# A change to a kernel

A Trainium2 kernel in raw Bass. Each change is traced through the code before it is run; then its result is given, and at the end why.

## The inputs

The reference program's inputs, by name, type and shape:

~~~text
x: float32 [8, 64, 256, 256]
L0_conv_mlp1_w: float32 [192, 64]
L0_conv_mlp1_b: float32 [192]
L0_conv_mlp2_w: float32 [64, 64]
L0_conv_mlp2_b: float32 [64]
L0_conv_sa1_w: float32 [64, 64]
L0_conv_sa2_w: float32 [128, 64]
L0_conv_bn_gamma: float32 [64]
L0_conv_bn_beta: float32 [64]
L1_conv_w1_real: float32 [64, 64, 32, 32]
L1_conv_w1_imag: float32 [64, 64, 32, 32]
L1_conv_w2_real: float32 [64, 64, 32, 32]
L1_conv_w2_imag: float32 [64, 64, 32, 32]
~~~

## The kernel

This version passes the check below. Parts that the changes do not touch are left out, as marked.

~~~python
from contextlib import ExitStack
import concourse.bass as bass
from concourse import mybir
import numpy as np
F32 = mybir.dt.float32
ACT = mybir.ActivationFunctionType
ALU = mybir.AluOpType
AX_X = mybir.AxisListType.X
P = 128
B, C, H, W = 8, 64, 256, 256
M1, M2 = 32, 32
NPIX = H * W
EPS = 1e-5
HALF = H // 2
NS = 4
DIRS = ((0, 1, 2, 3), (2, 3, 0, 1))
TR = 16
# ... lines 18 to 24 stand in the diff
NP = (NM + 1) // 2
KX = 2 * M1
CG = 8
NG = C // CG
RK = KX * M2
OFF = {}
def constants():
    parts = []
    def put(name, a):
        a = np.asarray(a, np.float64)
        full = np.zeros((P, a.shape[1]))
        full[: a.shape[0]] = a
        OFF[name] = (sum(q.shape[1] for q in parts), a.shape[1])
        parts.append(full)
    p = np.arange(P)
    c = p % C
    put("ident", np.eye(P))
    put("group", 0.25 * (c[:, None] // 2 == c[None, :] // 2))
    put("chan", 0.5 * (c[:, None] == c[None, :]))
    put("halfones", np.full((P, P), 0.5))
    put("ones", np.ones((P, P)))
    dmask = np.zeros((P, NS))
    for branch in range(2):
        for q in range(4):
            dmask[branch * C + q * 16: branch * C + (q + 1) * 16, DIRS[branch][q]] = 1
# ... lines 50 to 53 left out
    th = 2 * np.pi / H
    row = np.arange(H)
    frow = np.zeros((P, 2, C))
    for par in range(2):
        k = np.arange(par, NM, 2)
        a = th * np.outer(np.arange(P), k)
        frow[:, par, :len(k)] = np.cos(a)
        frow[:, par, NP:NP + len(k)] = np.sin(a)
    put("frow", frow.reshape(P, -1))
    col = np.arange(W)
    a = 2 * np.pi / W * np.outer(col, np.arange(M2))
# ... lines 65 to 73 left out
    ac = 2 * np.pi / W * np.outer(np.arange(M2), col)
# ... lines 75 to 78 left out
def program(nc, x, w1m, b1m, w2m, b2m, sa1, sa2, gamma, beta, wr1, wi1, wr2, wi2, const, out):
    top = ExitStack()
    with top:
        def sem(name):
            return top.enter_context(nc.semaphore(name))
        x1 = nc.dram_tensor("x1_scratch", (B, C, H, W), F32, kind="Internal").ap()
# ... lines 85 to 87 left out
        x_rows = x.rearrange("b c h w -> (b c) h w")
# ... lines 89 to 91 left out
        psum = top.enter_context(nc.psum_tensor("psum", [P, 4096], F32))
        def bank(n, cols=512, parts=P, first=0):
            return psum[first:first + parts, n * 512:n * 512 + cols]
        def sb(ctx, name, shape):
            return ctx.enter_context(nc.sbuf_tensor(name, shape, F32))
        def table(ctx, names):
            t = sb(ctx, "tab_" + "_".join(names), [P, sum(OFF[n][1] for n in names)])
            at, got = 0, {}
            for n in names:
                o, k = OFF[n]
                got[n] = (t[:, at:at + k], const[:, o:o + k])
                at += k
            return got
        params = sb(top, "params", [P, B + 1, 4])
        wall = sb(top, "wall", [P, B + 1, P])
        sums = sb(top, "sums", [P, B * 2 * NT])
        sqs = sb(top, "sqs", [P, B * 2 * NT])
        norm2 = sb(top, "norm2", [P, 2, B])
        means = sb(top, "means", [P, B])
        ph = ExitStack()
        with ph:
            XT = [sb(ph, f"stat_x{i}", [P, TR * W]) for i in range(2)]
# ... lines 114 to 117 left out
            junk = sb(ph, "junk", [P, W])
# ... lines 119 to 136 left out
            at = sb(ph, "at", [C, B])
# ... lines 138 to 144 left out
            s_x = [sem(f"stat_loaded{i}") for i in range(2)]
            stat_dve, stat_act = sem("stat_dve_done"), sem("stat_act_done")
            edge_order = sem("edge_order")
            weights = sem("weights_loaded")
            with nc.Block() as block:
                @block.sync
                def _(sp):
                    with sp.Fori(0, B) as b:
                        for t in range(NT):
                            sp.wait_ge(stat_dve, b * NT + t + 1)
                            sp.wait_ge(stat_act, b * NT + t + 1)
                            for s in range(2):
                                r0 = (s * HALF + t * TR) * W
                                sp.dma_start(XT[t % 2][s * C:(s + 1) * C, :],
                                             x_bc[bass.ds(b * C, C), r0:r0 + TR * W]
# ... lines 160 to 178 left out
                def _(act):
                    act.sem_inc(stat_act, 2)
                    act.sem_inc(edge_order, 1)
                    with act.Fori(0, B) as b:
                        k = 0
                        for t in range(NT):
                            act.wait_ge(s_x[t % 2], b * (NT // 2 * 32) + (t // 2 + 1) * 32)
                            xt = XT[t % 2][:, :].rearrange("p (r w) -> p r w", w=W)
                            todo = [(xt[:, :, 0], ecol, b * (NT * 2) + t * 2, TR),
                                    (xt[:, :, W - 1], ecol, b * (NT * 2) + t * 2 + 1, TR)]
                            if t == 0:
                                todo.append((xt[:, 0, :], erow, b * 2, W))
                            if t == NT - 1:
                                todo.append((xt[:, TR - 1, :], erow, b * 2 + 1, W))
                            for src, dst, idx, width in todo:
                                act.wait_ge(edge_order, b * (NT * 2 + 2) + k + 1)
                                act.activation(junk[:, 0:width], src, ACT.Copy,
                                               accum_out=dst[:, bass.ds(idx, 1)]).then_inc(edge_order, 1)
                                k += 1
                            act.wait_ge(edge_order, b * (NT * 2 + 2) + k + 1)
                            act.sem_inc(stat_act, 1)
                @block.vector
                def _(dve):
                    dve.sem_inc(stat_dve, 2)
                    with dve.Fori(0, B) as b:
                        for t in range(NT):
                            dve.wait_ge(s_x[t % 2], b * (NT // 2 * 32) + (t // 2 + 1) * 32)
                            for q in range(8):
                                last = nc.vector.bn_stats(stats[:, bass.ds(b * (NT * 48) + (t * 8 + q) * 6, 6)],
                                                          XT[t % 2][:, q * 512:(q + 1) * 512])
                            last.then_inc(stat_dve, 1)
# ... lines 210 to 222 left out
            prep = sem("prep")
# ... lines 224 to 226 left out
            with nc.Block() as block:
                @block.tensor
                def _(pe):
# ... lines 230 to 241 left out
                    nc.tensor.matmul(psum[:, 3584:3585], chan, col[:, 4:5], start=True, stop=True)
                    nc.tensor.matmul(psum[:, 3585:3586], halfones, col[:, 6:7], start=True,
                                     stop=True).then_inc(prep, 1)
                    pe.wait_ge(prep, at_("pooled"))
                    for q in range(4):
                        j = slice(q * 16, q * 16 + 16)
                        k = slice(C + q * 16, C + q * 16 + 16)
                        o = psum[0:B, j]
# ... lines 250 to 252 left out
                        last = nc.tensor.matmul(o, npix[0:1, :], b1r[:, k], start=False, stop=True)
                    last.then_inc(prep, 1)
# ... lines 255 to 271 left out
                    for b in range(B):
                        last = nc.tensor.matmul(psum[:, b * 256:(b + 1) * 256],
# ... lines 274 to 276 left out
                    last.then_inc(prep, 1)
# ... lines 278 to 288 left out
                def _(dve):
# ... lines 290 to 298 left out
                    v.scalar_tensor_tensor(out=sm[:, 1, :], in0=bank(4, B), scalar=-1.0, in1=sm[:, 0, :], op0=ALU.mult, op1=ALU.add).then_inc(prep, 1)
# ... lines 300 to 302 left out
                    v.tensor_tensor(sm[:, 3, :], sm[:, 2, :], var, ALU.add).then_inc(prep, 1)
                    dve.wait_ge(prep, at_("veps"))
                    v.tensor_scalar(sm[:, 4, :], bank(5, B), EPS, None, ALU.add).then_inc(prep, 1)
# ... lines 306 to 316 left out
                    v.scalar_tensor_tensor(out=sm[:, 20, :], in0=erow[:, 1::2], scalar=rowsel[:, 1:2], in1=sm[:, 19, :], op0=ALU.mult, op1=ALU.add).then_inc(prep, 1)
# ... lines 318 to 336 left out
                    v.tensor_tensor(sm[:, 28, :], sm[:, 26, :], sm[:, 27, :], ALU.add).then_inc(prep, 1)
# ... lines 338 to 344 left out
                    v.tensor_scalar(col[:, 2:3], psum[:, 3584:3585], 1.0 / B, EPS, ALU.mult, ALU.add).then_inc(prep, 1)
# ... lines 346 to 348 left out
                    v.reciprocal(col[:, 7:8], psum[:, 3585:3586]).then_inc(prep, 1)
# ... lines 350 to 372 left out
                    for d, (edge, sg) in enumerate(((23, 2.0), (23, -2.0), (22, 2.0), (22, -2.0))):
                        last = v.scalar_tensor_tensor(out=td[:, d, :], in0=sm[:, edge, :], scalar=sg,
                                                      in1=sm[:, 31, :], op0=ALU.mult, op1=ALU.add)
                    last.then_inc(prep, 1)
                    dve.wait_ge(prep, at_("pool_copy"))
                    v.tensor_copy(asb[:, :], psum[0:B, 0:C]).then_inc(prep, 1)
# ... lines 379 to 388 left out
                    v.tensor_tensor(soft[:, 0, :], soft[:, 3, :], soft[:, 4, :], ALU.add).then_inc(prep, 1)
# ... lines 390 to 397 left out
                    v.tensor_scalar(sm[:, 13, :], bank(1, B), b1c[:, :], None, ALU.add).then_inc(prep, 1)
                    dve.wait_ge(prep, at_("zb"))
                    v.tensor_tensor(sm[:, 14, :], sm[:, 13, :], bart[:, :], ALU.mult).then_inc(prep, 1)
                    dve.wait_ge(prep, at_("mask"))
                    v.tensor_tensor(mb[:, :, :], bart[:, :].unsqueeze(2).to_broadcast([P, B, NS]),
                                    dmask.unsqueeze(1).to_broadcast([P, B, NS]), ALU.mult).then_inc(prep, 1)
                    dve.wait_ge(prep, at_("w2s"))
                    v.tensor_tensor(w2s[:, :, :], bank(2).rearrange('p (b c) -> p b c', b=B),
                                    w2t[:, 0, :].unsqueeze(1).to_broadcast([P, B, C]), ALU.mult).then_inc(prep, 1)
                    dve.wait_ge(prep, at_("cb"))
                    v.tensor_scalar(sm[:, 15, :], bank(3, B), vec[:, 0:1], None, ALU.add).then_inc(prep, 1)
                    dve.wait_ge(prep, at_("cbr"))
                    v.tensor_tensor(params[:, 0:B, 3], sm[:, 15, :], r, ALU.mult).then_inc(prep, 1)
                    dve.wait_ge(prep, at_("rhs"))
                    for b in range(B):
                        last = v.tensor_tensor(rhs[:, b, :, :], w2s[:, b, :].unsqueeze(1).to_broadcast([P, NS, C]),
                                               mb[:, b, :].unsqueeze(2).to_broadcast([P, NS, C]), ALU.mult)
                    last.then_inc(prep, 1)
                    dve.wait_ge(prep, at_("wall"))
                    mats = psum[:, 0:B * 256].rearrange("p (b d o) -> p b d o", b=B, d=NS)
                    for b in range(B):
                        for half, slot, d in LAYOUT:
                            h = slice(half * C, (half + 1) * C)
                            v.tensor_scalar(wall[h, b, slot * C:(slot + 1) * C], mats[h, b, d, :],
# ... lines 422 to 428 stand in the diff
            SQ = sb(ph, "square", [P, SC])
# ... lines 430 to 537 stand in the diff
                        nc.vector.tensor_copy(wcur[j][:, :], wall[:, bass.ds(b, 1), :].rearrange("p a k -> p (a k)"))
                        nc.vector.tensor_copy(pcur[j][:, 0:4], params[:, bass.ds(b, 1), :].rearrange("p a k -> p (a k)"))
# ... lines 540 to 573 stand in the diff
            sv = sb(ph, "norm2_values", [P, 10, B])
            n2_tab, n2 = sem("norm2_table"), sem("norm2_steps")
            with nc.Block() as block:
                @block.sync
                def _(sp):
                    sp.dma_start(*T["group"]).then_inc(n2_tab, 16)
                @block.tensor
                def _(pe):
                    pe.wait_ge(n2_tab, 16)
                    pe.wait_ge(n2, 2)
                    nc.tensor.matmul(bank(0, 2 * B), T["group"][0], sv[:, 2:4, :].rearrange("p a b -> p (a b)"),
                                     start=True, stop=True).then_inc(n2, 1)
                @block.scalar
                def _(act):
                    act.wait_ge(n2, 6)
                    nc.scalar.activation(sv[:, 7, :], sv[:, 6, :], ACT.Sqrt).then_inc(n2, 1)
                @block.vector
                def _(dve):
                    v = nc.vector
                    inv = 1.0 / (HALF * W)
                    v.reduce_sum(sv[:, 0, :], sums[:, :].rearrange("p (b n) -> p b n", b=B), axis=AX_X)
                    v.reduce_sum(sv[:, 1, :], sqs[:, :].rearrange("p (b n) -> p b n", b=B), axis=AX_X).then_inc(n2, 1)
                    dve.wait_ge(n2, 1)
                    v.scalar_tensor_tensor(out=sv[:, 2, :], in0=sv[:, 0, :], scalar=inv, in1=params[:, 0:B, 2],
# ... lines 598 to 601 left out
                    v.tensor_tensor(sv[:, 9, :], params[:, 0:B, 2], bank(0, B), ALU.add).then_inc(n2, 1)
# ... lines 603 to 605 left out
                    v.scalar_tensor_tensor(out=sv[:, 6, :], in0=bank(0, 2 * B)[:, B:], scalar=EPS, in1=sv[:, 5, :],
                                           op0=ALU.add, op1=ALU.subtract).then_inc(n2, 1)
# ... lines 608 to 612 left out
        ph = ExitStack()
        with ph:
# ... lines 615 to 618 left out
            XW = [sb(ph, f"fwd_x{i}", [P, 2, CG, W]) for i in range(2)]
            ED = [[sb(ph, f"fwd_{n}{i}", [P, CG, W]) for n in ("sum", "diff")] for i in range(2)]
            RS = [sb(ph, f"fwd_rows{i}", [P, 512]) for i in range(2)]
            A = [sb(ph, f"fwd_cols{i}", [P, 2, 4 * NP, C]) for i in range(2)]
            XB = sb(ph, "fwd_modes", [C, 3, KX, M2])
            ncur = [sb(ph, f"ncur{i}", [P, 2]) for i in range(2)]
            tab, loaded = sem("fwd_tables"), [sem(f"fwd_loaded{i}") for i in range(2)]
            sum_done, diff_done = sem("fwd_sum"), sem("fwd_diff")
            row_done, row_out, tr_done, tr_out = (sem("fwd_" + n) for n in ("row", "row_out", "tr", "tr_out"))
            col_done, col_act, col_dve = (sem("fwd_" + n) for n in ("col", "col_act", "col_dve"))
            cur, neg_done, modes_stored, modes_free = (sem("fwd_" + n) for n in ("cur", "neg", "stored", "free"))
            NR = C // 2
            with nc.Block() as block:
                @block.sync
                def _(sp):
                    for n in ("ident", "frow", "fcol"):
                        sp.dma_start(*T[n]).then_inc(tab, 16)
                    with sp.Fori(0, B // 2) as i:
                        for j in range(2):
                            for g in range(NG):
                                G0 = j * NG + g
                                sp.wait_ge(sum_done, i * (2 * NG) + G0 + 1)
                                sp.wait_ge(diff_done, i * (2 * NG) + G0 + 1)
                                for a in range(2):
                                    sp.dma_start(XW[g % 2][:, a, :, :],
                                                 x1_rows[a * P:(a + 1) * P, bass.ds((i * 2 + j) * C + g * CG, CG), :]
                                                 ).then_inc(loaded[g % 2], 16)
                @block.tensor
                def _(pe):
                    pe.sem_inc(row_done, 8)
                    pe.sem_inc(tr_done, 2)
                    pe.sem_inc(col_done, 10)
                    pe.wait_ge(tab, 48)
                    with pe.Fori(0, B // 2) as i:
                        def rows(n):
# ... lines 654 to 658 left out
                            for par in range(2):
                                last = nc.tensor.matmul(bank(n % 2, 512, C, par * C), frow[:, par, :],
                                                        ED[G0 % 2][par][:, 2 * cp:2 * cp + 2, :],
                                                        start=True, stop=True)
                            last.then_inc(row_done, 1)
                        def transposes(n):
                            pe.wait_ge(row_out, i * (2 * NR) + 2 + n + 1)
                            pe.wait_ge(tr_out, i * (2 * NR) + n + 1)
                            for q in range(4):
                                at = (2 + n % 2) * 512 + q * P
                                last = nc.tensor.transpose(psum[:, at:at + P], RS[n % 2][:, q * P:(q + 1) * P], ident)
                            last.then_inc(tr_done, 1)
                        for j in range(2):
# ... lines 672 to 677 left out
                            for m in range(5):
# ... lines 679 to 683 left out
                                for p in range(4 * m, min(4 * m + 4, 17)):
                                    wide = 2 if p < 16 else 1
                                    o = psum[0:wide * C, (4 + m % 4) * 512 + p % 4 * P:(4 + m % 4) * 512 + (p % 4 + 1) * P]
                                    for q in range(4):
                                        a, k = q // 2, q % 2
                                        mode = k * 2 * NP + 2 * p
                                        last = nc.tensor.matmul(
                                            o, A[j][:, a, mode:mode + wide, :].rearrange("p m c -> p (m c)"),
                                            fcol[:, a, k, :], start=(q == 0), stop=(q == 3))
                                last.then_inc(col_done, 1)
                def col_copies(m):
                    if m == 4:
                        return [(0, 0, 1, 1, 63)]
                    got = []
                    for par in range(2):
                        k = 8 * m + par
                        got.append((par, 0, 4, 0, k))
                        if k == 0:
                            got.append((par, 1, 3, 1, 31 + 2))
                        else:
                            got.append((par, 0, 4, 1, 31 + k))
                    return got
                def col_views(m, par, first, count, sign, pos):
                    src = psum[par * C:(par + 1) * C, (4 + m % 4) * 512:(5 + m % 4) * 512] \
                        .rearrange("p (s g r k) -> p s g r k", s=4, g=2, r=2)[:, first:first + count, sign, :, :]
                    dst = XB[:, 0:2, pos:pos + 2 * count - 1:2, :].rearrange("p r s k -> p s r k")
                    return dst, src
                @block.scalar
                def _(act):
                    act.sem_inc(row_out, 2)
                    act.sem_inc(col_act, 1)
                    with act.Fori(0, B // 2) as i:
                        for j in range(2):
# ... lines 717 to 722 left out
                            for m in (0, 2):
                                act.wait_ge(col_done, i * 10 + j * 5 + 10 + m + 1)
                                for par, first, count, sign, pos in col_copies(m):
                                    dst, src = col_views(m, par, first, count, sign, pos)
                                    last = nc.scalar.activation(dst, src, ACT.Copy,
                                                                scale=ncur[j][par * C:(par + 1) * C, 0:1])
                                last.then_inc(col_act, 1)
                @block.vector
                def _(dve):
                    dve.sem_inc(tr_out, 2)
                    dve.sem_inc(col_dve, 1)
                    dve.sem_inc(sum_done, 2)
                    with dve.Fori(0, B // 2) as i:
                        def sums_of(G0):
                            dve.wait_ge(loaded[G0 % 2], i * (NG * 32) + (G0 // 2 + 1) * 32)
                            dve.wait_ge(row_done, i * (2 * NR) + 4 * G0 + 4)
                            nc.vector.tensor_tensor(ED[G0 % 2][0][:, :, :], XW[G0 % 2][:, 0, :, :],
                                                    XW[G0 % 2][:, 1, :, :], ALU.add).then_inc(sum_done, 1)
                        sums_of(0)
                        for j in range(2):
                            dve.wait_ge(col_done, i * 10 + j * 5 + 5)
                            dve.wait_ge(col_act, i * 4 + 1)
                            nc.vector.tensor_copy(ncur[j][:, :], norm2[:, :, bass.ds(i * 2 + j, 1)]
                                                  .rearrange("p a b -> p (a b)")).then_inc(cur, 1)
                            for n in range(j * NR, (j + 1) * NR):
# ... lines 748 to 752 left out
                                dst = A[j][:, :, :, c0:c0 + 2].rearrange("p a m c -> p c a m")
                                for par in range(2):
                                    last = nc.vector.tensor_copy(dst[:, :, :, par::2],
                                                                 src[:, :, :, par * C:par * C + 2 * NP])
                                last.then_inc(tr_out, 1)
                            dve.wait_ge(cur, i * 2 + j + 1)
                            dve.wait_ge(modes_free, i * 2 + j + 1)
                            for m in (1, 3, 4):
                                dve.wait_ge(col_done, i * 10 + j * 5 + 10 + m + 1)
                                for par, first, count, sign, pos in col_copies(m):
                                    dst, src = col_views(m, par, first, count, sign, pos)
                                    last = nc.vector.tensor_scalar(dst, src, ncur[j][par * C:(par + 1) * C, 0:1],
                                                                   None, ALU.mult)
                                last.then_inc(col_dve, 1)
                            dve.wait_ge(col_act, i * 4 + j * 2 + 3)
                            dve.wait_ge(col_dve, i * 6 + j * 3 + 4)
                            nc.vector.tensor_tensor(XB[:, 0, 0, 0:1], XB[:, 0, 0, 0:1], ncur[j][0:C, 1:2], ALU.add)
# ... lines 770 to 772 left out
                def _(pool):
                    pool.sem_inc(modes_free, 1)
                    pool.sem_inc(diff_done, 2)
                    with pool.Fori(0, B // 2) as i:
                        def diffs_of(G0):
                            pool.wait_ge(loaded[G0 % 2], i * (NG * 32) + (G0 // 2 + 1) * 32)
# ... lines 779 to 781 left out
                        for j in range(2):
# ... lines 783 to 786 left out
                            for p0, r, q, w in ((0, 0, 0, 2), (C, 0, 2, 1), (C, 1, 0, 1)):
                                pool.dma_start(
                                    xd[p0:p0 + C, bass.ds(b, 1), r:r + w, :, :].rearrange("p b r k m -> p (b r k m)"),
                                    XB[:, q:q + w, :, :].rearrange("p r k m -> p (r k m)")).then_inc(modes_stored, 16)
                            pool.wait_ge(modes_stored, i * 96 + j * 48 + 48)
                            pool.sem_inc(modes_free, 1)
                    pool.wait_ge(modes_stored, B * 48)
        ph = ExitStack()
        with ph:
# ... lines 796 to 798 left out
            loaded = [sem(f"mode_loaded{i}") for i in range(2)]
            stored = [sem(f"mode_stored{i}") for i in range(2)]
            mixed, out_act, out_dve, zero = sem("mode_mixed"), sem("mode_out_act"), sem("mode_out_dve"), sem("mode_zero")
            views = [[a.rearrange("i o x y -> i o (x y)") for a in pair] for pair in ((wr1, wi1), (wr2, wi2))]
            xm = xd.rearrange("p b r k m -> p (b r) (k m)")
            with nc.Block() as block:
                @block.sync
                def _(sp):
                    for s in range(2):
                        with sp.Fori(0, 4) as i:
                            for j in range(2):
                                sp.wait_ge(mixed, (i * 2 + j) + 8 * s + 1)
                                cw = i * 2 + j
                                for q in range(2):
                                    sp.dma_start(WT[j][q * C:(q + 1) * C, :, :],
                                                 views[s][q][:, :, bass.ds(cw * P, P)]).then_inc(loaded[j], 16)
                                pos = cw * P if s == 0 else cw * (-P) + (KX - 4) * M2
                                sp.dma_start(XM[j][:, :, :], xm[:, :, bass.ds(pos, P)]).then_inc(loaded[j], 16)
                @block.tensor
                def _(pe):
                    pe.sem_inc(mixed, 2)
                    pe.wait_ge(zero, 1)
                    for s in range(2):
                        with pe.Fori(0, 4) as i:
                            for j in range(2):
                                pe.wait_ge(loaded[j], i * 48 + 48 * (4 * s + 1))
                                pe.wait_ge(out_act, i * 2 + j + 8 * s + 1)
                                pe.wait_ge(out_dve, i * 2 + j + 8 * s + 1)
                                for ky in range(M2):
                                    for k in range(4):
                                        kx = k if s == 0 else 3 - k
                                        at = j * 2048 + ky * C
                                        last = nc.tensor.matmul(psum[32 * k:32 * k + 2 * B, at:at + C],
                                                                XM[j][:, :, kx * M2 + ky],
                                                                WT[j][:, :, k * M2 + ky], start=True, stop=True)
                                last.then_inc(mixed, 1)
                @block.scalar
                def _(act):
                    act.sem_inc(out_act, 2)
                    for j in range(2):
                        act.sem_inc(stored[j], 16)
                    for s in range(2):
                        with act.Fori(0, 4) as i:
                            for j in range(2):
                                act.wait_ge(mixed, i * 2 + j + 8 * s + 3)
                                act.wait_ge(stored[j], i * 64 + 256 * s + 16)
                                nc.scalar.activation(YS[j][:, 0:1024], psum[:, j * 2048:j * 2048 + 1024],
# ... lines 846 to 848 left out
                                for k in range(4):
                                    act.dma_start(yd[:, bass.ds((i * 2 + j) * 4 + 32 * s + k, 1), :, :]
                                                  .rearrange("q k m c -> q (k m c)"),
                                                  YS[j][32 * k:32 * k + 2 * B, :]).then_inc(stored[j], 16)
                    for j in range(2):
                        act.wait_ge(stored[j], 8 * 64 + 16)
                @block.vector
                def _(dve):
                    dve.sem_inc(out_dve, 2)
                    nc.vector.memset(psum[:, :], 0.0).then_inc(zero, 1)
                    for s in range(2):
                        with dve.Fori(0, 4) as i:
                            for j in range(2):
                                dve.wait_ge(mixed, i * 2 + j + 8 * s + 3)
                                dve.wait_ge(stored[j], i * 64 + 256 * s + 16)
                                nc.vector.tensor_copy(YS[j][:, 1024:2048], psum[:, j * 2048 + 1024:j * 2048 + 2048]
                                                      ).then_inc(out_dve, 1)
        ph = ExitStack()
        with ph:
            T = table(ph, ["irow", "icol", "sign"])
            irow, icol, sign = (T[n][0] for n in ("irow", "icol", "sign"))
            NX = 4
            XW = [sb(ph, f"inv_x{i}", [P, 2, CG, W]) for i in range(NX)]
# ... lines 872 to 874 left out
            TS = [sb(ph, f"inv_t{i}", [P, W]) for i in range(2)]
            tab, y_loaded = sem("inv_tables"), sem("inv_y_loaded")
            loaded = [sem(f"inv_loaded{i}") for i in range(NX)]
            stored = [sem(f"inv_stored{i}") for i in range(NX)]
            x_free = sem("inv_x_free")
            y_ready, row_done, row_out, col_done, added = (sem("inv_" + n) for n in ("y", "row", "row_out", "col", "added"))
            NR = C // 2
            out_rows_ = out_rows
            with nc.Block() as block:
                @block.sync
                def _(sp):
                    for n in ("irow", "icol", "sign"):
                        sp.dma_start(*T[n]).then_inc(tab, 16)
                    with sp.Fori(0, B // 2) as i:
                        for j in range(2):
                            b = i * 2 + j
                            sp.wait_ge(y_ready, b + 1)
# ... lines 892 to 897 left out
                            for g in range(NG):
                                G0 = j * NG + g
                                sp.wait_ge(x_free, i * (2 * NG) + G0 + 1)
                                for a in range(2):
                                    sp.dma_start(XW[g % NX][:, a, :, :],
                                                 x1_rows[a * P:(a + 1) * P, bass.ds(b * C + g * CG, CG), :]
                                                 ).then_inc(loaded[g % NX], 16)
                @block.tensor
                def _(pe):
                    pe.sem_inc(row_done, 2 * NR)
                    pe.sem_inc(col_done, 2)
                    pe.wait_ge(tab, 48)
                    with pe.Fori(0, B // 2) as i:
# ... lines 911 to 918 left out
                        def cols(n):
                            pe.wait_ge(row_out, i * (2 * NR) + 2 + n + 1)
                            pe.wait_ge(added, i * (2 * NR) + n + 1)
                            for a in range(2):
                                last = nc.tensor.matmul(bank(n % 2 * 2 + a), TS[n % 2][:, a * P:(a + 1) * P], icol,
                                                        start=True, stop=True)
                            last.then_inc(col_done, 1)
# ... lines 926 to 931 left out
                def _(act):
                    act.sem_inc(row_out, 2)
                    act.sem_inc(y_ready, 1)
                    act.wait_ge(tab, 48)
                    with act.Fori(0, B // 2) as i:
                        for j in range(2):
# ... lines 938 to 940 left out
                            nc.scalar.activation(YY[j][:, :, 1, :], YB[:, :, :].rearrange("p k c -> p c k"), ACT.Copy,
                                                 scale=sign[:, 0:1]).then_inc(y_ready, 1)
                            for n in range(j * NR, (j + 1) * NR):
                                act.wait_ge(row_done, i * (2 * NR) + 2 * NR + n + 1)
                                act.wait_ge(col_done, i * (2 * NR) + n + 1)
                                nc.scalar.activation(TS[n % 2][:, :], bank(6 + n % 2, W), ACT.Copy).then_inc(row_out, 1)
                @block.vector
                def _(dve):
                    dve.sem_inc(added, 2)
                    with dve.Fori(0, B // 2) as i:
                        for n in range(2 * NR):
                            G0, cp = n // 4, n % 4
                            xw = XW[G0 % NX][:, :, 2 * cp:2 * cp + 2, :].rearrange("p a c w -> p a (c w)")
                            if cp == 0:
                                dve.wait_ge(loaded[G0 % NX], i * (2 * NG // NX * 32) + G0 // NX * 32 + 32)
                            dve.wait_ge(col_done, i * (2 * NR) + 2 + n + 1)
                            nc.vector.tensor_tensor(xw, xw, psum[:, n % 2 * 1024:n % 2 * 1024 + 1024]
                                                    .rearrange("p (a k) -> p a k", a=2), ALU.add).then_inc(added, 1)
                @block.gpsimd
                def _(pool):
                    pool.sem_inc(x_free, NX)
                    with pool.Fori(0, B // 2) as i:
                        for G0 in range(2 * NG + 1):
                            if G0 < 2 * NG:
                                pool.wait_ge(added, i * (2 * NR) + 2 + 4 * (G0 + 1))
                                for a in range(2):
                                    pool.dma_start(out_rows[a * P:(a + 1) * P, bass.ds(i * 2 * C + G0 * CG, CG), :],
                                                   XW[G0 % NX][:, a, :, :]).then_inc(stored[G0 % NX], 16)
                            if G0 >= 1:
                                G1 = G0 - 1
                                pool.wait_ge(stored[G1 % NX], i * (2 * NG // NX * 32) + (G1 // NX + 1) * 32)
                                pool.sem_inc(x_free, 1)
                    for q in range(NX):
                        pool.wait_ge(stored[q], B * NG // NX * 32)
# ... lines 975 to 993 left out
~~~

## The check

Each version is built for the chip and then run in the instruction-level simulator with its race detector on. The run must end, and the outputs must be finite and agree with the reference within bounds. A version can fail by a data race, a semaphore race, a deadlock, NaN or inf, wrong values, a read of memory that it has not written, or a refusal by the build. The simulator fills memory that was never written with NaN and refuses most reads of bytes that still belong to an earlier tile.

## Change 1, to the kernel above

~~~diff
--- before.py
+++ after.py
@@ -18,7 +18,7 @@
 NT = HALF // TR
 SP_ = 8
 SC = SP_ * W
-MR = 32
+MR = 2 * SP_
 LAYOUT = ((0, 0, 2), (1, 0, 1), (0, 1, 0), (1, 1, 3))
 PITCH = W + 1
 NM = M1 + 1
@@ -422,7 +422,8 @@
                                             sm[h, 6, b:b + 1], None, ALU.mult)
         ph = ExitStack()
         with ph:
-            XT = [sb(ph, f"mix_x{i}", [P, MR + 1, PITCH]) for i in range(2)]
+            NX = 4
+            XT = [sb(ph, f"mix_x{i}", [P, MR + 1, PITCH]) for i in range(NX)]
             XC = [sb(ph, f"centred{i}", [P, SC]) for i in range(2)]
             G = [sb(ph, f"gated{i}", [P, SC]) for i in range(2)]
             XO = [sb(ph, f"mix_out{i}", [P, SC]) for i in range(2)]
@@ -430,108 +431,130 @@
             one = sb(ph, "one", [P, MR + 1])
             wcur = [sb(ph, f"wcur{i}", [P, P]) for i in range(2)]
             pcur = [sb(ph, f"pcur{i}", [P, 6]) for i in range(2)]
-            loaded = [sem(f"mix_loaded{i}") for i in range(2)]
+            loaded = [sem(f"mix_loaded{i}") for i in range(NX)]
             stored = [sem(f"mix_stored{i}") for i in range(2)]
             one_set = sem("mix_one_set")
-            padded, batch_ready, xc_done = sem("mix_padded"), sem("mix_batch_ready"), sem("mix_xc")
-            sig_done, conv_done, sq_done = sem("mix_sig"), sem("mix_conv"), sem("mix_sq")
-            g_done, h_done, o_done = sem("mix_g"), sem("mix_h"), sem("mix_o")
-            NTM = H // MR
-            NB = 2 * NTM
-            CR = NB
+            doubled, padded, batch_ready = sem("mix_doubled"), sem("mix_padded"), sem("mix_batch_ready")
+            xc_done, sig_done, conv_done, sq_done = (sem("mix_" + n) for n in ("xc", "sig", "conv", "sq"))
+            g_dve, g_pool, h_done, o_done = (sem("mix_" + n) for n in ("g_dve", "g_pool", "h", "o"))
+            NB = H // MR
+            NI = 2 * NB
+            ITER = B // 2
             x1_par = x1.rearrange("b c (r e) w -> (b c) r e w", e=2)
+            def on_pool(n):
+                return n % 2 == 1
+            def bytes_of(i, n):
+                q, t = n % NX, n % NB
+                edge = 16 if q in (0, NX - 1) else 0
+                batch = NB // NX * 32 + edge
+                return i * (2 * batch) + n // NB * batch + (t // NX + 1) * 32 + (edge if q == 0 or t == NB - 1 else 0)
+            def iterations(engine, body):
+                with engine.Fori(0, ITER - 1) as i:
+                    body(i, False)
+                body(ITER - 1, True)
             with nc.Block() as block:
                 @block.sync
                 def _(sp):
-                    with sp.Fori(0, B // 2) as i:
-                        for j in range(2):
-                            ch = bass.ds((i * 2 + j) * C, C)
-                            for t in range(NTM):
-                                T0 = j * NTM + t
-                                sp.wait_ge(o_done, i * (2 * NB) + CR + 2 * T0 - 2)
-                                for half in range(2):
-                                    dst = XT[t % 2][half * C:(half + 1) * C, :, 1 - half:1 - half + W]
-                                    r0 = t * MR - 1 + half
-                                    lo, hi = max(r0, 0), min(r0 + MR + 1, H)
-                                    sp.dma_start(dst[:, lo - r0:hi - r0, :], x_rows[ch, lo:hi, :]
-                                                 ).then_inc(loaded[t % 2], 16)
-                                if t == 0:
-                                    sp.dma_start(XT[0][0:C, 0:1, 1:W + 1], x_rows[ch, 0:1, :]).then_inc(loaded[0], 16)
-                                if t == NTM - 1:
-                                    sp.dma_start(XT[1][C:P, MR:MR + 1, 0:W], x_rows[ch, H - 1:H, :]
-                                                 ).then_inc(loaded[1], 16)
+                    with sp.Fori(0, ITER) as i:
+                        for n in range(NI):
+                            ch = bass.ds((i * 2 + n // NB) * C, C)
+                            t, xt = n % NB, XT[n % NX]
+                            sp.wait_ge(conv_done, i * NI + n + 1)
+                            sp.wait_ge(xc_done, i * NI + n + 1)
+                            r0 = t * MR - 1
+                            lo = max(r0, 0)
+                            sp.dma_start(xt[0:C, lo - r0:MR // 2 + 1, 1:W + 1],
+                                         x_rows[ch, lo:r0 + MR // 2 + 1, :]).then_inc(loaded[n % NX], 16)
+                            hi = min(r0 + MR + 2, H)
+                            sp.dma_start(xt[C:P, MR // 2:hi - r0 - 1, 0:W],
+                                         x_rows[ch, r0 + 1 + MR // 2:hi, :]).then_inc(loaded[n % NX], 16)
+                            if t == 0:
+                                sp.dma_start(xt[0:C, 0:1, 1:W + 1], x_rows[ch, 0:1, :]).then_inc(loaded[n % NX], 16)
+                            if t == NB - 1:
+                                sp.dma_start(xt[C:P, MR:MR + 1, 0:W], x_rows[ch, H - 1:H, :]
+                                             ).then_inc(loaded[n % NX], 16)
                     for k in range(2):
-                        sp.wait_ge(stored[k], B * NTM * 32 + 16)
+                        sp.wait_ge(stored[k], B * NB // 2 * 32 + 16)
                 @block.gpsimd
                 def _(pool):
                     nc.gpsimd.memset(one[:, :], 1.0).then_inc(one_set, 1)
                     pool.wait_ge(one_set, 1)
-                    with pool.Fori(0, B // 2) as i:
-                        for j in range(2):
-                            for t in range(NTM):
-                                got = (t // 2 + 1) * 32 + (16 if t % 2 == 0 or t == NTM - 1 else 0)
-                                pool.wait_ge(loaded[t % 2], i * (2 * (NTM * 16 + 16)) + j * (NTM * 16 + 16) + got)
-                                for half, to, of in ((0, 0, 1), (1, W, W - 1)):
-                                    h = slice(half * C, (half + 1) * C)
-                                    last = nc.gpsimd.tensor_tensor(XT[t % 2][h, :, to], XT[t % 2][h, :, of],
-                                                                   one[h, :], ALU.mult)
-                                last.then_inc(padded, 1)
+                    def pad(i, n):
+                        pool.wait_ge(doubled, i * NI + n + 1)
+                        for half, to, of in ((0, 0, 1), (1, W, W - 1)):
+                            h = slice(half * C, (half + 1) * C)
+                            last = nc.gpsimd.tensor_tensor(XT[n % NX][h, :, to], XT[n % NX][h, :, of],
+                                                           one[h, :], ALU.mult)
+                        last.then_inc(padded, 1)
+                    pad(0, 0)
+                    pad(0, 1)
+                    def body(i, final):
+                        for n in range(NI):
+                            if not (final and n + 2 >= NI):
+                                pad(i, n + 2)
+                            if on_pool(n):
+                                k = n % 2
+                                pool.wait_ge(sig_done, i * NI + n + 1)
+                                nc.gpsimd.tensor_tensor(G[k][:, :], XC[k][:, :], G[k][:, :],
+                                                        ALU.mult).then_inc(g_pool, 1)
+                    iterations(pool, body)
                 @block.tensor
                 def _(pe):
-                    with pe.Fori(0, B // 2) as i:
-                        for j in range(2):
-                            pe.wait_ge(batch_ready, i * 2 + j + 1)
-                            for t in range(NTM):
-                                pe.wait_ge(padded, i * (2 * NTM) + j * NTM + t + 1)
-                                for k in range(2):
-                                    n = (j * NTM + t) * 2 + k
-                                    pe.wait_ge(h_done, i * (2 * NB) + CR + n - 1)
-                                    for m in range(2):
-                                        for q in range(4):
-                                            for par in range(2):
-                                                r0 = 1 - m + par + 2 * (k * SP_ + q * 2)
-                                                last = nc.tensor.matmul(bank(k * 4 + q, 512, C, par * C),
-                                                                        wcur[j][:, m * C:(m + 1) * C],
-                                                                        XT[t % 2][:, r0:r0 + 3:2, m:m + W],
-                                                                        start=(m == 0), stop=(m == 1))
-                                    last.then_inc(conv_done, 1)
+                    pe.sem_inc(conv_done, NX)
+                    with pe.Fori(0, ITER) as i:
+                        for n in range(NI):
+                            j, k = n // NB, n % 2
+                            if n % NB == 0:
+                                pe.wait_ge(batch_ready, i * 2 + j + 1)
+                            pe.wait_ge(padded, i * NI + n + 1)
+                            pe.wait_ge(h_done, i * NI + n + 1)
+                            for m in range(2):
+                                for q in range(4):
+                                    for par in range(2):
+                                        r0 = 1 - m + par + q * 4
+                                        last = nc.tensor.matmul(bank(k * 4 + q, 512, C, par * C),
+                                                                wcur[j][:, m * C:(m + 1) * C],
+                                                                XT[n % NX][:, r0:r0 + 3:2, m:m + W],
+                                                                start=(m == 0), stop=(m == 1))
+                            last.then_inc(conv_done, 1)
                 @block.scalar
                 def _(act):
-                    act.sem_inc(sq_done, CR)
+                    act.sem_inc(sq_done, 2)
+                    act.sem_inc(xc_done, NX)
                     for k in range(2):
                         act.sem_inc(stored[k], 16)
-                    with act.Fori(0, B // 2) as i:
-                        def gate(n):
-                            j, t, k = n // NB, n // 2 % NTM, n % 2
-                            if n % NB == 0:
-                                act.wait_ge(batch_ready, i * 2 + j + 1)
-                            act.wait_ge(padded, i * (2 * NTM) + n // 2 + 1)
-                            act.wait_ge(o_done, i * (2 * NB) + CR + n - 1)
-                            for half in range(2):
-                                h = slice(half * C, (half + 1) * C)
-                                r0 = 1 + 2 * k * SP_
-                                last = nc.scalar.activation(
-                                    XC[k][h, :].rearrange("p (r w) -> p r w", w=W),
-                                    XT[t % 2][h, r0:r0 + 2 * SP_ - 1:2, 1 - half:1 - half + W],
-                                    ACT.Identity, bias=pcur[j][h, 4:5])
-                            last.then_inc(xc_done, 1)
-                            act.wait_ge(xc_done, i * (2 * NB) + n + 1)
-                            nc.scalar.activation(G[k][:, :], XC[k][:, :], ACT.Sigmoid,
-                                                 bias=pcur[j][:, 1:2], scale=pcur[j][:, 0:1]).then_inc(sig_done, 1)
-                        gate(0)
-                        for n in range(2 * NB):
-                            if n + 1 < 2 * NB:
-                                gate(n + 1)
-                            j, t, k = n // NB, n // 2 % NTM, n % 2
-                            act.wait_ge(o_done, i * (2 * NB) + CR + n + 1)
-                            y0 = (t * 2 + k) * SP_
+                    def gate(i, n):
+                        j, k = n // NB % 2, n % 2
+                        if n % NB == 0:
+                            act.wait_ge(batch_ready, i * 2 + n // NB + 1)
+                        act.wait_ge(padded, i * NI + n + 1)
+                        act.wait_ge(o_done, i * NI + n + 1)
+                        for half in range(2):
+                            h = slice(half * C, (half + 1) * C)
+                            last = nc.scalar.activation(
+                                XC[k][h, :].rearrange("p (r w) -> p r w", w=W),
+                                XT[n % NX][h, 1:MR:2, 1 - half:1 - half + W],
+                                ACT.Identity, bias=pcur[j][h, 4:5])
+                        last.then_inc(xc_done, 1)
+                        act.wait_ge(xc_done, i * NI + NX + n + 1)
+                        nc.scalar.activation(G[k][:, :], XC[k][:, :], ACT.Sigmoid,
+                                             bias=pcur[j][:, 1:2], scale=pcur[j][:, 0:1]).then_inc(sig_done, 1)
+                    gate(0, 0)
+                    gate(0, 1)
+                    def body(i, final):
+                        for n in range(NI):
+                            j, k, y0 = n // NB, n % 2, n % NB * SP_
+                            act.wait_ge(o_done, i * NI + 2 + n + 1)
                             for par in range(2):
                                 act.dma_start(x1_par[bass.ds((i * 2 + j) * C, C), y0:y0 + SP_, par, :],
                                               XO[k][par * C:(par + 1) * C, :].rearrange("p (r w) -> p r w", w=W)
                                               ).then_inc(stored[k], 16)
-                            act.wait_ge(sq_done, i * (2 * NB) + CR + n)
+                            if not (final and n + 2 >= NI):
+                                gate(i, n + 2)
+                            act.wait_ge(sq_done, i * NI + n + 2)
                             nc.scalar.activation(SQ[:, :], XO[k][:, :], ACT.Square, bias=pcur[j][:, 4:5],
-                                                 accum_out=sqs[:, bass.ds(i * (2 * NB) + n, 1)]).then_inc(sq_done, 1)
+                                                 accum_out=sqs[:, bass.ds(i * NI + n, 1)]).then_inc(sq_done, 1)
+                    iterations(act, body)
                 @block.vector
                 def _(dve):
                     def take(b, j):
@@ -540,34 +563,43 @@
                         nc.vector.tensor_scalar(pcur[j][:, 4:5],
                                                 params[:, bass.ds(b, 1), 2:3].rearrange("p a k -> p (a k)"),
                                                 -1.0, None, ALU.mult).then_inc(batch_ready, 1)
-                    dve.sem_inc(h_done, CR)
-                    dve.sem_inc(o_done, CR)
+                    def double(i, n):
+                        dve.wait_ge(loaded[n % NX], bytes_of(i, n))
+                        xt, h = XT[n % NX], MR // 2
+                        nc.vector.tensor_copy(xt[C:P, 0:h, 0:W], xt[0:C, 1:h + 1, 1:W + 1])
+                        nc.vector.tensor_copy(xt[0:C, h + 1:MR + 1, 1:W + 1], xt[C:P, h:MR, 0:W]).then_inc(doubled, 1)
+                    dve.sem_inc(h_done, 2)
+                    dve.sem_inc(o_done, 2)
                     take(0, 0)
                     dve.wait_ge(batch_ready, 1)
-                    with dve.Fori(0, B // 2) as i:
-                        for j in range(2):
-                            for t in range(NTM):
-                                for k in range(2):
-                                    n = (j * NTM + t) * 2 + k
-                                    dve.wait_ge(sig_done, i * (2 * NB) + n + 1)
-                                    nc.vector.tensor_tensor(G[k][:, :], XC[k][:, :], G[k][:, :],
-                                                            ALU.mult).then_inc(g_done, 1)
-                                    dve.wait_ge(conv_done, i * (2 * NB) + n + 1)
-                                    dve.wait_ge(g_done, i * (2 * NB) + n + 1)
-                                    nc.vector.scalar_tensor_tensor(out=G[k][:, :], in0=psum[:, k * SC:(k + 1) * SC],
-                                                                   scalar=pcur[j][:, 3:4], in1=G[k][:, :],
-                                                                   op0=ALU.add, op1=ALU.mult).then_inc(h_done, 1)
-                                    dve.wait_ge(h_done, i * (2 * NB) + CR + n + 1)
-                                    dve.wait_ge(stored[k], i * (NB * 32) + n // 2 * 32 + 16)
-                                    dve.wait_ge(sq_done, i * (2 * NB) + CR + n - 1)
-                                    nc.vector.scalar_tensor_tensor(out=XO[k][:, :], in0=XC[k][:, :],
-                                                                   scalar=pcur[j][:, 2:3], in1=G[k][:, :],
-                                                                   op0=ALU.add, op1=ALU.add,
-                                                                   accum_out=sums[:, bass.ds(i * (2 * NB) + n, 1)]
-                                                                   ).then_inc(o_done, 1)
-                                    if t == NTM // 2 and k == 1:
-                                        take(i * 2 + j + 1, 1 - j)
-                                        dve.wait_ge(batch_ready, i * 2 + j + 2)
+                    double(0, 0)
+                    double(0, 1)
+                    def body(i, final):
+                        for n in range(NI):
+                            j, k = n // NB, n % 2
+                            if not (final and n + 2 >= NI):
+                                double(i, n + 2)
+                            if not on_pool(n):
+                                dve.wait_ge(sig_done, i * NI + n + 1)
+                                nc.vector.tensor_tensor(G[k][:, :], XC[k][:, :], G[k][:, :],
+                                                        ALU.mult).then_inc(g_dve, 1)
+                            dve.wait_ge(conv_done, i * NI + NX + n + 1)
+                            dve.wait_ge(g_pool if on_pool(n) else g_dve, i * NB + n // 2 + 1)
+                            nc.vector.scalar_tensor_tensor(out=G[k][:, :], in0=psum[:, k * SC:(k + 1) * SC],
+                                                           scalar=pcur[j][:, 3:4], in1=G[k][:, :],
+                                                           op0=ALU.add, op1=ALU.mult).then_inc(h_done, 1)
+                            dve.wait_ge(h_done, i * NI + 2 + n + 1)
+                            dve.wait_ge(stored[k], i * (NB * 32) + n // 2 * 32 + 16)
+                            dve.wait_ge(sq_done, i * NI + n + 1)
+                            nc.vector.scalar_tensor_tensor(out=XO[k][:, :], in0=XC[k][:, :],
+                                                           scalar=pcur[j][:, 2:3], in1=G[k][:, :],
+                                                           op0=ALU.add, op1=ALU.add,
+                                                           accum_out=sums[:, bass.ds(i * NI + n, 1)]
+                                                           ).then_inc(o_done, 1)
+                            if n % NB == NB // 2:
+                                take(i * 2 + j + 1, 1 - j)
+                                dve.wait_ge(batch_ready, i * 2 + j + 2)
+                    iterations(dve, body)
         ph = ExitStack()
         with ph:
             T = table(ph, ["group"])
~~~

### Trace

1. The diff, hunk by hunk.
- Hunk 1: `MR` goes from 32 to 16, so NB = 16, NI = 32, ITER = 4.
- Hunk 2: `XT` becomes 4 slots of [128, 17, 257].
- Hunk 3: new semaphores `doubled`, `g_dve`, `g_pool`, four `loaded`; helpers `bytes_of`, `iterations`. SP loads half of each tile; Pool pads and does the odd gate products; PE and ACT index by `n`.
- Hunk 4: DVE gains `double`, two cross-partition copies in `XT`; new waits.

2. Who writes every byte of `xt`? With r0 = 16t − 1 and h = 8, the lower half row r holds x row r0 + r, the upper half row r holds r0 + 1 + r. DMA 1 fills lower rows 0..8 (1..8 at t = 0, row 0 by the edge DMA). DMA 2 fills upper rows 8..16: hi = r0 + 18, destination `8:17`, 9 rows, source 9 rows. At t = 15, r0 = 239, hi = 256, destination `8:16`, source 248:256, and the edge DMA fills row 16. Copy 1 gives upper 0..7 from lower 1..8; copy 2 gives lower 9..16 from upper 8..15. Both shifts match r0 + 1 + r. `pad` fills column 0 (lower) and column W (upper). All 17 × 257 elements are written, with the old content.

3. Do the two copies overlap, and does one increment cover both? Copy 1 reads lower 1..8 and writes upper 0..7; copy 2 reads upper 8..15 and writes lower 9..16: disjoint. The Trainium skill, page "PSUM — Partial Sum Buffer", gives the VectorE queue as strict FIFO; the increment sits on the second engine instruction. Each copy has one SBUF input and fp32 operands, starting at partitions 0 and 64, so the two-input quadrant rule is not touched.

4. Does `bytes_of` count correctly? Per batch each slot takes 4 tiles × 32 = 128, plus 16 on slot 0 (t = 0) and slot 3 (t = 15). n = 0: 32 + 16 = 48, three DMAs. n = 1: 32. n = 3: 32. n = 4: 64 + 16 = 80. n = 15: 128 + 16 = 144. n = 16: 144 + 48 = 192. Lookahead n = 32: 2·144 + 48, the same as `bytes_of(i+1, 0)`. The last, i = 3, n = 31: 864 + 144 + 144 = 1152 = 8·144. The next load on a slot waits on readers that follow this wait, so only one tile is in flight per semaphore.

5. Can a load overwrite a slot in use? Let N = i·32 + n. SP waits `conv_done` ≥ N + 1 and `xc_done` ≥ N + 1, both primed with 4: conv and centring of N − 4 are done. Both waited on `padded` ≥ N − 3, which follows `doubled`. All readers of the slot are covered.

6. `XC[k]` and `G[k]` rewritten by `gate(N)`: `o_done` ≥ N + 1, primed 2, means the output step of N − 2 is done, the last reader of both. `xc_done` ≥ N + 5 covers the centring before the sigmoid. The product waits `sig_done` ≥ N + 1. The wait `i * NB + n // 2 + 1`: 16 products per engine per trip; n = 0 needs `g_dve` 1, n = 1 needs `g_pool` 1, i = 3, n = 31 needs 64, the total.

7. PSUM banks k·4..k·4+3. PE waits `h_done` ≥ N + 1, primed 2: the read of N − 2 on the same banks has finished. DVE waits `conv_done` ≥ N + 5, conv N. Rows r0 = 1 − m + par + 4q reach at most 14 and 16, inside 17. The `start` pattern per bank and partition half is one group each, m = 0 then m = 1.

8. `XO[k]`. The write for N waits `stored[k]` ≥ i·512 + (n//2)·32 + 16: n = 2 needs 48, the priming plus both stores of n = 0. `sq_done` ≥ N + 1 means Square N − 2. ACT stores after `o_done` ≥ N + 3. Square waits `sq_done` ≥ N + 2, Square N − 1, closing the write of `SQ`. The final wait is 8·16//2·32 + 16 = 2064 = 64 tiles·32 + 16. Column index N of `sums` runs to 127, within B·2·NT = 128. Store rows y0 = 8t with parity cover x rows 16t..16t+15.

9. Does `take` overwrite `pcur[1-j]`, `wcur[1-j]` while in use? It runs at t = 8. The old users are tiles of the previous batch; the last is Square of its t = 15. DVE at t = 8 has waited `sq_done` up to t = 6, and squares are chained by their own wait, so that read is ordered. `conv_done` covers `wcur`. The new readers: `gate(i, n+2)` at n + 2 = 32, i = 0 waits `batch_ready` ≥ 3, the take at n = 24, and uses j = 32//16 % 2 = 0. Square at n = 16 comes after gate(16), which waited. The last take has b = 8, inside B + 1; line 422 region and the writer of row 8 are left out, and the old code took the same index.

10. Deadlock? DVE body n starts with `double(n+2)`, needing load n + 2, needing conv and centring of n − 2, both earlier. Pool body n: `pad(n+2)`, then for odd n the product after `sig_done` n + 1. `gate(n)` is issued in ACT body n − 2 after `o_done` of n − 2 and `padded` n. Pad n is in Pool body n − 2, preceded only by product n − 3. First trips: doubles 0, 1, 2; pads 0, 1, 2; gates 0, 1; conv 0; product 0; output 0; ACT stores 0, gate 2. Each wait points backward. In the final trip, lookahead is dropped at n = 30, 31 on all three engines, so totals are 128 each and no wait exceeds them.

11. Semaphore races. `pe.sem_inc(conv_done, NX)` and `act.sem_inc(xc_done, NX)` precede their engine's increments; each counting semaphore has one incrementing engine. `stored[k]` has ACT priming before DMAs that ACT issues later, and waits fall at whole pairs. `loaded` waits fall at whole tiles.

12. Pool ordering. Consecutive Pool instructions are not ordered across cores, per the Trainium skill, page "GPSIMD Engine Reference". Pad and product touch different tensors (`XT`, `one` versus `G`, `XC`); the two pads touch disjoint halves. The product has SBUF operands only, legal on GpSimd.

13. Space. `XT` is 4 × 17·257·4 = 69,904 bytes against 2 × 33·257·4 = 67,848 before: about 2 KiB growth. In the peeled trip, `bass.ds` gets plain integers and `pad(0, 0)` integer waits, ordinary values.

14. Weighing. No fault was found in coverage, counts or ordering. The riskiest new access is the reload of `XT[n % NX]` after `double` and `pad` have written into it, closed by `sp.wait_ge(conv_done, i * NI + n + 1)` and `sp.wait_ge(xc_done, i * NI + n + 1)`; next is the read of copy 1's output, resting on the increment of copy 2. The version is expected to pass.

Verdict before the run: it passes the check (chance of passing: 80 in 100).

### Result

The version failed with a data race.

~~~text
RaceCondition: Serialization hazard (Pool instruction with Q7 core 0 reading SBUF partitions 64-79 then Pool instruction with Q7 core 4 reading SBUF partitions 64-79): the earlier instruction is Pool instruction #38 and engine Pool is only synchronized with Pool instructions through #34 when the current instruction issues; two Q7 cores both reading, or both writing, the same 16 SBUF partitions at the same time can corrupt data and hang the Pool engine (seen on trn2 hardware). Make the Pool engine wait for the earlier instruction's completion before it issues the current one.
Earlier instruction:
I-1679 :  PL TensorTensor out=[dt.float32@mix_x3_set+279872:[[4369, 64], [257, 17]]] in=[dt.float32@mix_x3_set+279871:[[4369, 64], [257, 17]], dt.float32@one_set+1088:[[17, 64], [1, 17]]] op=AluOpType.mult  update:S[mix_padded]++1
Current instruction:
I-1683 :  PL TensorTensor wait:S[mix_sig]>=R[Pool_tmp_1680] out=[dt.float32@gated1_set:[[2048, 128], [1, 2048]]] in=[dt.float32@centred1_set:[[2048, 128], [1, 2048]], dt.float32@gated1_set:[[2048, 128], [1, 2048]]] op=AluOpType.mult  update:S[mix_g_pool]++1
~~~

## Trying a fix

The message pairs #38, the half 1 pad of `mix_x3`, with the first `mix_g_pool` product. Q7 cores count from an operand's start partition: the pad starts at 64, so core 0 reads 64-79; the 128-partition product has core 4 read them. In body n = 1, `pad(i, n + 2)` issues #37 and #38, then the product waits only `sig_done`, which proves pads through tile 1, #34. The line `nc.gpsimd.tensor_tensor(G[k][:, :], ...)`, moved to Pool, set it off. This repair makes Pool await its newest pad; `padded` counts exactly that, before the product, capped in the final trip, where the last pad brings 128. The reverse order is closed: `pad(n + 3)` waits `doubled`, which DVE increments after its `g_pool` wait for n.

~~~diff
--- before.py
+++ after.py
@@ -495,4 +495,5 @@
                             if on_pool(n):
                                 k = n % 2
+                                pool.wait_ge(padded, i * NI + (min(n + 3, NI) if final else n + 3))
                                 pool.wait_ge(sig_done, i * NI + n + 1)
                                 nc.gpsimd.tensor_tensor(G[k][:, :], XC[k][:, :], G[k][:, :],
~~~

The wait counts tiles 0 through n + 2, so #38 has completed before the product issues. All those pads are already issued, so no cycle arises; in the final trip n = 29 and n = 31 both wait for 128, the total. No space is added, and only Pool increments `padded`. The return order from product to pad rests on the chain through DVE, which the detector should follow as it followed `sig_done` to #34. A hidden second fault is the main risk; a pass is likely. Chance of passing: 86 in 100.

The patched version passed the check.

The pass confirms the added `padded` wait, and the detector reported nothing from product back to pad, where no direct wait was added; the patched version was not run on a chip. The patch cures the fault: Pool now issues each product only after its newest pad has completed. It gives up the overlap between the cores' work on that pad and the product. The split of products between engines stays whole.

## Why change 1 failed

The rule comes from the message: when different Q7 cores would both read, or both write, the same 16 partitions in two Pool instructions, the earlier one's completion must be awaited before the later one issues, whatever tensors they name. In the passing kernel that Pool loop held only pads, whose two halves use the same cores on separate partitions, and the full-width `memset` was closed by `pool.wait_ge(one_set, 1)`. The message reports corruption and hangs seen on trn2. No chip run is shown.

The trace in hindsight. Step 12 reached the pair and closed it wrongly: "Pad and product touch different tensors (`XT`, `one` versus `G`, `XC`)". It cited the warning that consecutive Pool instructions do not order the cores, then assumed that only shared bytes matter. It compared the halves of the two pads, but never the partition ranges of pad and product. The warning it cited covers reading what another core wrote; the rule for two reads, or two writes, comes from the message.

Step 10 has a slip: "preceded only by product n − 3" holds for even n; for odd n the last Pool product is n − 4. Step 9 calls the "line 422 region" left out, though the diff prints it from line 422 on. Step 14 inherits the error of step 12: "No fault was found in coverage, counts or ordering" is false for ordering, and neither access it ranks as riskiest is the one that failed.

To carry over. When a change puts two compute instructions on the Pool queue whose operands start at different partitions, so that different cores read, or write, the same 16 partitions (here a full-width one beside one that starts at partition 64), check in both orders that the earlier one's completion is awaited, directly or through a chain of other engines' waits, even if the tensors differ. A wait that arrives through another engine may cover only an older tile when the loop looks ahead.
